# A change to a kernel

A Trainium2 kernel in Tile. Each change is traced through the code before it is run; then its result is given, and at the end why.

## The inputs

The reference program's inputs, by name, type and shape:

~~~text
x: float32 [128, 64, 128]
ctx_1024: float32 [128, 64, 128]
mask_1xS2_if1: int32 [1, 64]
L0_xattn_ln1_g: float32 [128]
L0_xattn_ln1_b: float32 [128]
L0_xattn_w_qkv: float32 [384, 128]
L0_xattn_w_prj1: float32 [128, 128]
L0_xattn_b_prj1: float32 [128]
L0_xattn_ln2_g: float32 [128]
L0_xattn_ln2_b: float32 [128]
L0_xattn_w_q: float32 [128, 128]
L0_xattn_w_kv: float32 [256, 128]
L0_xattn_w_prj2: float32 [128, 128]
L0_xattn_b_prj2: float32 [128]
L0_xattn_ln3_g: float32 [128]
L0_xattn_ln3_b: float32 [128]
L0_xattn_w_fc1: float32 [512, 128]
L0_xattn_b_fc1: float32 [512]
L0_xattn_w_fc2: float32 [128, 512]
L0_xattn_b_fc2: float32 [128]
L1_xattn_norm_w: float32 [128]
L1_xattn_Wq: float32 [128, 128]
L1_xattn_Wkv: float32 [256, 128]
L1_xattn_Wo: float32 [128, 128]
L2_xattn_Wqkv: float32 [128, 384]
L2_xattn_Wo1: float32 [128, 128]
L2_xattn_bo1: float32 [128]
L2_xattn_g1: float32 [128]
L2_xattn_b1: float32 [128]
L2_xattn_Wq: float32 [128, 128]
L2_xattn_Wk: float32 [128, 128]
L2_xattn_Wv: float32 [128, 128]
L2_xattn_Wo2: float32 [128, 128]
L2_xattn_bo2: float32 [128]
L2_xattn_g2: float32 [128]
L2_xattn_b2: float32 [128]
L2_xattn_W1: float32 [128, 512]
L2_xattn_bf1: float32 [512]
L2_xattn_W2: float32 [512, 128]
L2_xattn_bf2: float32 [128]
L2_xattn_g3: float32 [128]
L2_xattn_b3: float32 [128]
L3_xattn_Wqkv: float32 [128, 384]
L3_xattn_bqkv: float32 [384]
L3_xattn_Wos: float32 [128, 128]
L3_xattn_bos: float32 [128]
L3_xattn_Wq: float32 [128, 128]
L3_xattn_bq: float32 [128]
L3_xattn_Wkv: float32 [128, 256]
L3_xattn_bkv: float32 [256]
L3_xattn_Woc: float32 [128, 128]
L3_xattn_boc: float32 [128]
L3_xattn_W1: float32 [128, 512]
L3_xattn_b1: float32 [512]
L3_xattn_W2: float32 [512, 128]
L3_xattn_b2: float32 [128]
~~~

## The kernel

This version passes the check below. Parts that the changes do not touch are left out, as marked.

~~~python
import collections
import types
from contextlib import ExitStack
import numpy as np
import concourse.bass as bass
import concourse.tile as tile
from concourse import mybir
from concourse._compat import with_exitstack
from concourse.masks import make_identity
F32 = mybir.dt.float32
F32R = mybir.dt.float32r
BF16 = mybir.dt.bfloat16
I32 = mybir.dt.int32
AF = mybir.ActivationFunctionType
ALU = mybir.AluOpType
AX = mybir.AxisListType
PSUM = bass.MemoryType.PSUM
P = 128
SEQ = 64
HEADS = 16
HD = 8
NT = 4
GT = NT * P
GB = GT // SEQ
NU = 2
SG = GB // NU
TU = SG * SEQ
NP = HEADS // 2
NPAIR = GB // 2
NC = NP // 2
HID = 512
NC4 = HID // P
SCALE = HD ** -0.5
BIG = 2.0 ** 100
NQ = 4
NK = HEADS // NQ
QUART = P // NK
R_PAD, R_MAX = 0, 49
R_STEP = 11
R_LAST = (3 * NK - 1) * R_STEP
LAG = 3
W_COLS = {
    0: dict(wq1=(0, 128), wk1=(128, 128), wv1=(256, 128), wo1=(384, 128), wq2=(512, 128), wk2=(640, 128),
            wv2=(768, 128), wo2=(896, 128), fc2=(1024, 512)),
    1: dict(wq=(0, 128), wqr=(128, 128), wk=(256, 128), wkr=(384, 128), wv=(512, 128), wo=(640, 128)),
}
W_COLS[2] = W_COLS[3] = W_COLS[0]
W_WIDTH = 1536
W_PUT = {0: ("wq1", "wk1", "wq2", "wk2"), 1: ("wq", "wqr", "wk", "wkr")}
W_PUT[2] = W_PUT[3] = W_PUT[0]
COLS = ["L0_ln1_g", "L0_ln1_b", "L0_ln2_g", "L0_ln2_b", "L0_ln3_g", "L0_ln3_b", "L1_norm_w",
        "L2_g1", "L2_b1", "L2_g2", "L2_b2", "L3_bq1", "L3_bk1", "L3_bq2", "L3_bk2",
        "L3_bv1", "L3_bv2",
        *[f"L{n}_bf1_{c}" for n in (0, 2, 3) for c in range(NC4)]]
B_PUT = ("L3_bq1", "L3_bk1", "L3_bq2", "L3_bk2")
ROWS = ["L0_bo1", "L0_bo2", "L0_bf2", "L2_bo1", "L2_g1", "L2_b1", "L2_bo2", "L2_g2", "L2_b2", "L2_bf2",
        "L2_g3", "L2_b3", "L3_bo1", "L3_bo2", "L3_bf2"]
K_COS, K_SIN, K_CAUSAL, K_WIDTH = 0, 64, 128, 192
VO = HD + 1
VW = 16
BUFS = dict(
    m=3, s=1, w=1, st=3, mv=3, rstd=3, xn=2, hT=3, ctx=3, t=2, mx=2, d=2, mt=2, ms=2, e=4, a=2, rs=2, o=2, oT=2,
    bv=1, mask_t=1, qk=4,
    n=1, qx=3, kx=2, v=3, mr=4,
)
LAID_OUT = ("n", "qx", "kx", "v", "mr")
IN_TURN = [kind for kind in BUFS if kind != "m"]
class Buf:
    def __init__(self, kind=None):
        self.kind, self.writers, self.readers, self.users, self.t = kind, [], [], set(), None
class Part:
    def __init__(self, engine, us, run, block, form):
        self.engine, self.us, self.run, self.block, self.form = engine, us, run, block, form
        self.before, self.after = set(), []
class Plan:
    AFTER = dict(PE=0.3, DVE=0.15, ACT=0.15, POOL=0.15, SP=0.1)
    SWITCH, SAME, HURRY, HOLD_UP, DMA_LAG, KB_US, PERIOD = 0.15, 3.0, 12.0, 0.4, 2.2, 230.0, 11.0
    def __init__(self):
        self.parts, self.block = [], 0
    def add(self, engine, us, run, reads=(), writes=(), fresh=(), form=None, kb=0, hurry=False):
        p = Part(engine, us, run, self.block, form)
        p.fresh, p.kb, p.hurry = tuple(fresh), kb, hurry
        for b in reads:
            p.before.update(b.writers)
        for b in writes:
            p.before.update(b.writers, b.readers)
        for b in reads:
            b.readers.append(p)
        for b in writes:
            if b.readers:
                b.writers, b.readers = [], []
            b.writers.append(p)
        for b in (*reads, *writes):
            if b.kind:
                b.users.add(p)
        p.before.discard(p)
        for q in p.before:
            q.after.append(p)
        self.parts.append(p)
        return p
    def length(self, p):
        return p.us + (self.DMA_LAG + p.kb / self.KB_US if p.engine == "SP" else 0.0)
    def order(self):
# ... lines 104 to 109 left out
        turn = {}
# ... lines 111 to 121 left out
        turn = dict.fromkeys(turn, 0)
# ... lines 123 to 127 left out
        def begin_at(p):
            at = p.ready
            for kind, n in p.need.items():
                if p.turn.get(kind, turn.get(kind)) != turn.get(kind) or len(free[kind]) < n:
                    return None
                at = max(at, *free[kind][:n])
            return at
        while len(out) < len(self.parts):
            started, later = False, []
            for engine in list(queues):
# ... lines 138 to 177 left out
                for q in p.after:
                    q.waits -= 1
                    q.ready = max(q.ready, end + (self.AFTER[engine] if q.engine != engine or engine == "SP" else 0.0))
                    if not q.waits:
                        queues.setdefault(q.engine, []).append(q)
                out.append(p)
                started = True
            if not started:
                assert later, "the plan is stuck"
                now = min(later)
        self.span = now
        return out
@with_exitstack
def kernel_body(ctx, tc, x, ctxT, mask, w0, w1, w2, w3, f0, f2, f3, cols, rows, consts, factors, out):
    nc = tc.nc
    ng = x.shape[0] // GT
    cp = ctx.enter_context(tc.tile_pool(name="const", bufs=1))
    pools = {}
    for kind, n in BUFS.items():
        if kind in LAID_OUT:
            continue
        space = {"space": PSUM} if kind in ("m", "s", "w") else {}
        pools[kind] = ctx.enter_context(tc.tile_pool(name=f"p_{kind}", bufs=n, **space))
    def make(b, shape, dtype, name):
        b.t = pools[b.kind].tile(shape, dtype, tag=b.kind, name=name)
        return b.t
    ps = ctx.enter_context(tc.tile_pool(name="ps", bufs=1, space=PSUM))
    averages = ps.tile([P, GT], F32, tag="averages", name="averages")
    x_dram = x.rearrange("(g t p) d -> g p t d", t=NT, p=P)
    out_dram = out.rearrange("(g t p) d -> g p t d", t=NT, p=P)
    xs = [cp.tile([P, NT, P], F32, tag=f"x{g}", name=f"x{g}") for g in range(ng)]
    col_sb = cp.tile([P, len(COLS)], F32, tag="cols", name="col_sb")
    col_put = cp.tile([P, len(B_PUT)], F32, tag="col_put", name="col_put")
    row_sb = cp.tile([P, len(ROWS) * P], F32, tag="rows", name="row_sb")
    const_sb = cp.tile([P, K_WIDTH], F32, tag="consts", name="const_sb")
    mask_i = cp.tile([P, SEQ], I32, tag="mask_i", name="mask_i")
    ws = [cp.tile([P, W_WIDTH], F32, tag=f"w{i}", name=f"w{i}") for i in range(2)]
    w_put = [cp.tile([P, 4, P], F32, tag=f"wp{i}", name=f"wp{i}") for i in range(2)]
    f_high, f_low = (cp.tile([P, HID], F32R, tag=f"f_{t}", name=f"f_{t}") for t in ("high", "low"))
    ident = cp.tile([P, P], F32, tag="ident", name="ident")
    ident_b = cp.tile([P, P], BF16, tag="ident_b", name="ident_b")
    nhalf = cp.tile([P, NT], F32, tag="nhalf", name="nhalf")
    wide = cp.tile([P, BUFS["kx"] + BUFS["qx"], NQ, GT], F32, tag="wide", name="wide")
    vbds = [cp.tile([P, NPAIR, HEADS, 2, VO], F32, tag=f"v{i}", name=f"v{i}") for i in range(BUFS["v"])]
    ones = cp.tile([P, 2 * NQ * SEQ], BF16, tag="ones", name="ones")
    minus = cp.tile([P, SEQ], BF16, tag="minus", name="minus")
    minus_row = cp.tile([P, 1], F32, tag="minus_row", name="minus_row")
    mrs = [cp.tile([P, NQ, TU], BF16, tag=f"mr{i}", name=f"mr{i}") for i in range(BUFS["mr"])]
    pad = cp.tile([P, SEQ], F32, tag="pad", name="pad")
    pad_neg = cp.tile([P, SEQ], BF16, tag="pad_neg", name="pad_neg")
    self_sees = cp.tile([P, SEQ], F32, tag="self_sees", name="self_sees")
    plan = Plan()
    add = plan.add
    X = [Buf() for _ in range(ng)]
    W, WP = [Buf(), Buf()], [Buf(), Buf()]
    F, COL, COLP, CONST, MASKI, IDENT, IDENTB, PADS = (Buf() for _ in range(8))
    ROW = {name: Buf() for name in ROWS}
    MASKS = {"causal": Buf(), "self": Buf(), None: None, "cross": PADS}
    def wt(n, name):
        start, width = W_COLS[n][name]
        return ws[n % 2][:, start:start + width]
    def wp(n, name):
        return w_put[n % 2][:, W_PUT[n].index(name)]
    def load_weights(n):
        w, to = (w0, w1, w2, w3)[n], ws[n % 2]
        width, at = w.shape[1], 0
        for name, (start, cols_in) in W_COLS[n].items():
            if name.startswith("wo"):
                for h in range(2):
                    nc.sync.dma_start(
                        to[h * SEQ:(h + 1) * SEQ, start:start + P],
                        bass.AP(
                            tensor=w.tensor, offset=w.offset + at + h * P,
                            ap=[[VW * width, HEADS // 2], [width, HD], [1, P]],
                        ),
                    )
                at += 2 * P
            else:
                nc.sync.dma_start(to[:, start:start + cols_in], w[:, at:at + cols_in])
                at += cols_in
    def put_weights(n, name):
        w = wt(n, name).rearrange("p (k h d) -> p k d h", k=NK, d=HD)
        to = wp(n, name).rearrange("p (k d h) -> p k d h", k=NK, d=HD)
        if name.startswith("wq"):
            nc.vector.tensor_scalar(to, w, SCALE, None, ALU.mult)
        else:
            nc.vector.tensor_copy(to, w)
    def plan_weights(n):
        add("SP", 1.0, lambda: load_weights(n), writes=[W[n % 2]], kb=700)
        for name in W_PUT[n]:
            add("DVE", 0.3, lambda name=name: put_weights(n, name), [W[n % 2]], [WP[n % 2]])
    def put_rows(to, of, width, per_head=True):
        step = of.ap[0][0]
        for k in range(NK):
            nc.sync.dma_start(to[k * QUART:(k + 1) * QUART], bass.AP(
                tensor=of.tensor, offset=of.offset + (k * QUART * step if per_head else 0),
                ap=[[step, HD], [HD * step if per_head else 0, NQ], [1, width]],
            ))
    def plan_mlp_weights(n):
        fc = Buf("xn")
        def load():
            nc.sync.dma_start(make(fc, [P, HID], F32, "fc"), {0: f0, 2: f2, 3: f3}[n])
        def terms():
            nc.vector.tensor_copy(f_high, fc.t)
            nc.vector.tensor_tensor(f_low, fc.t, f_high.bitcast(F32), ALU.subtract)
        add("SP", 0.09, load, writes=[fc], fresh=[fc], kb=256)
        add("DVE", 1.2, terms, [fc], [F])
    def col(name):
        i = COLS.index(name)
        return col_sb[:, i:i + 1]
    def row(name):
        i = ROWS.index(name)
        return row_sb[:, i * P:(i + 1) * P].unsqueeze(1).to_broadcast([P, NT, P])
# ... lines 291 to 293 left out
    masks = {
        (name, side): cp.tile([P, SEQ], BF16, tag=f"{name}_{side}", name=f"{name}_{side}")
        for name in ("causal", "self") for side in "qk"
    }
    def plan_mask(name, sees, reads):
        mt_, pm = Buf("mask_t"), Buf("m")
        def lay_out():
            m = make(mt_, [P, 2, SEQ], F32, "mask_t")
            nc.vector.tensor_scalar(m, sees.unsqueeze(1).to_broadcast([P, 2, SEQ]), 1.0, BIG, ALU.subtract, ALU.mult)
            nc.vector.tensor_copy(masks[name, "q"], m[:, 0, :])
        def turn():
            nc.tensor.transpose(make(pm, [P, P], F32, "pm"), mt_.t.rearrange("p e k -> p (e k)"), ident)
        add("DVE", 0.5, lay_out, reads, [mt_, MASKS[name]], [mt_])
        add("PE", 0.3, turn, [mt_, IDENT], [pm], [pm])
        add("DVE", 0.3, lambda: nc.vector.tensor_copy(masks[name, "k"], pm.t[:, 0:SEQ]), [pm], [MASKS[name]])
    def lay_out_pads():
        nc.vector.tensor_copy(pad, mask_i)
        nc.vector.tensor_scalar(pad_neg, pad, 1.0, BIG, ALU.subtract, ALU.mult)
        nc.vector.tensor_mul(self_sees, causal, pad)
    def plan_normalized(g, eps, rms=False):
        xg = xs[g]
        st, mv, rstd, xn = Buf("st"), Buf("mv"), Buf("rstd"), Buf("xn")
        def stats(ts):
            if ts[0] == 0:
                make(st, [P, NT, 6], F32, "st")
            for t in ts:
                nc.vector.bn_stats(st.t[:, t, :], xg[:, t, :])
        def gathered():
            make(mv, [P, NT, 2], F32, "mv")
            for t in range(NT):
                nc.vector.bn_aggr(mv.t[:, t, :], st.t[:, t, :])
        def spread():
            r = make(rstd, [P, NT], F32, "rstd")
            if rms:
                nc.gpsimd.tensor_tensor(r, mv.t[:, :, 0], mv.t[:, :, 0], ALU.mult)
                nc.gpsimd.tensor_tensor(r, r, mv.t[:, :, 1], ALU.add)
                nc.gpsimd.tensor_scalar(r, r, eps, None, ALU.add)
            else:
                nc.gpsimd.tensor_scalar(r, mv.t[:, :, 1], eps, None, ALU.add)
            nc.gpsimd.tensor_tensor(r, r, nhalf, ALU.pow)
        def scaled(ts):
            if ts[0] == 0:
                make(xn, [P, NT, P], F32, "xn")
            for t in ts:
                r = rstd.t[:, t:t + 1]
                if rms:
                    nc.vector.tensor_scalar(xn.t[:, t, :], xg[:, t, :], r, None, ALU.mult)
                else:
                    nc.vector.tensor_scalar(xn.t[:, t, :], xg[:, t, :], mv.t[:, t, 0:1], r, ALU.subtract, ALU.mult)
# ... lines 343 to 348 left out
        return xn
    def plan_transposed(src, reads, dst, evacuate):
        pt = Buf("m")
        def turn():
            make(pt, [P, NT, P], F32, "pt")
            make(dst, [P, GT], F32, "turned")
            for t in range(NT):
                nc.tensor.transpose(pt.t[:, t, :], src()[:, t, :], ident)
        add("PE", 0.5, turn, [*reads, IDENT], [pt], [pt, dst], "full")
        add("ACT", 0.68, lambda: evacuate(dst.t, pt.t.rearrange("p t d -> p (t d)")), [pt], [dst])
    def plan_affine(g, xn, gain, bias):
        xg = xs[g]
        add("POOL", 1.28, lambda: nc.gpsimd.tensor_tensor(xg, xn.t, row(gain), ALU.mult), [xn, ROW[gain]], [X[g]])
        add("POOL", 1.28, lambda: nc.gpsimd.tensor_tensor(xg, xg, row(bias), ALU.add), [ROW[bias]], [X[g]])
    def plan_hidden(s, g, out_bias, kind="hT"):
        xg = xs[g]
        norm = s["norm"]
# ... lines 366 to 368 left out
        src, reads, xn = (lambda: xg), [X[g]], None
# ... lines 370 to 374 left out
        hT = Buf(kind)
# ... lines 376 to 380 left out
            add("POOL", 1.28, lambda: nc.gpsimd.tensor_tensor(xg, xg, row(out_bias), ALU.add), [ROW[out_bias]], [X[g]])
        return hT
    def in_sequences(a):
        return a.rearrange("p (b k) -> p b k", b=GB)
    def tokens_of(b):
        return slice(b * SEQ, (b + 1) * SEQ)
    def plan_operand(side, both, n, w, wr, src, bias=None, pad_by=None):
        a, b, r = Buf("m"), Buf("m"), Buf("t")
        to = lambda: both.t[:, side]
        def project(out, w, i, first=False):
            if first and i == 0:
                for pm in (a, b) if wr is not None else (a,):
                    make(pm, [P, GT], F32, "pm")
                if side == 0:
                    make(both, [P, 2, GT], F32, "qk")
                if wr is not None:
                    make(r, [P, GT], F32, "t")
            half = slice(i * TU, (i + 1) * TU)
            nc.tensor.matmul(out.t[:, half], w, src.t[:, half], start=True, stop=True)
        mine = Buf()
        done = lambda: both.users.add(plan.parts[-1])
        fresh = [a, *([both] if side == 0 else []), *([b, r] if wr is not None else [])]
        for i in range(2):
            add("PE", 0.48, lambda i=i: project(a, w, i, True), [src, WP[n % 2]], [a, r, both], [] if i else fresh, "full")
        if wr is not None:
            for i in range(2):
                add("PE", 0.48, lambda i=i: project(b, wr, i), [src, WP[n % 2]], [b, r], form="full")
            add("DVE", 0.7, lambda: nc.vector.tensor_tensor(
                in_sequences(to()), in_sequences(a.t), rope_cos, ALU.mult), [a, CONST], [mine])
            done()
            add("DVE", 0.7, lambda: nc.vector.tensor_tensor(
                in_sequences(r.t), in_sequences(b.t), rope_sin, ALU.mult), [b, CONST], [r])
            add("POOL", 1.28, lambda: nc.gpsimd.tensor_tensor(to(), to(), r.t, ALU.add), [r], [mine])
        elif pad_by is not None:
            add("DVE", 0.7, lambda: nc.vector.tensor_tensor(
                in_sequences(to()), in_sequences(a.t), by_seq(pad_by), ALU.mult), [a, PADS], [mine])
        elif bias is not None:
            add("ACT", 0.7, lambda: nc.scalar.activation(to(), a.t, AF.Identity, bias=bias), [a, COLP], [mine])
        else:
            add("ACT", 0.6, lambda: nc.scalar.copy(to(), a.t), [a], [mine])
        done()
        return mine
    counts = dict(kx=0, qx=0, v=0, mr=0)
    def next_of(kind):
        i = counts[kind] % BUFS[kind]
        counts[kind] += 1
        return i
    def plan_spread(both, k, q):
        kx, qx, placed = Buf("kx"), Buf("qx"), Buf()
        def place():
            i, j = next_of("kx"), BUFS["kx"] + next_of("qx")
            kx.t, qx.t = wide[:, i], wide[:, j]
            row = wide.ap[0][0]
            for h in range(NQ):
                to = bass.AP(
                    tensor=wide.tensor, offset=wide.offset + h * row + i * NQ * GT + h * GT,
                    ap=[[NQ * row, QUART], [(j - i) * NQ * GT, 2], [1, GT]],
                )
                nc.sync.dma_start(to, both.t[h::NQ])
        add("SP", 2.2, place, [k, q, both], [placed, kx, qx], [kx, qx], kb=512)
        return kx, qx
    def quarter(k, rows=QUART):
        return slice(k * QUART, k * QUART + rows)
    def mask_steps(mask, side, to, kp):
        for i in range(2):
            k = 2 * kp + i
            for c in range(2):
                out = to[c * SEQ:(c + 1) * SEQ, i]
                if mask == "cross":
                    one = quarter(k, 1)
                    keys = pad_neg[one].unsqueeze(1).to_broadcast([1, 2 * NQ, SEQ])
                    pair = (ones[one, 0:SEQ], keys) if side == 0 else (pad_neg[one], ones[one])
                else:
                    half = slice(i * SEQ, (i + 1) * SEQ)
                    m = masks[mask, "qk"[side]][half].unsqueeze(1).to_broadcast([SEQ, 2 * NQ, SEQ])
                    pair = ident_b[half, half], m
                yield out, pair[0], pair[1], True, False
    def score_steps(f, kp, to):
        if f.mask:
            yield from mask_steps(f.mask, 0, to, kp)
        for t in range(2):
            for i in range(2):
                k = 2 * kp + i
                for c in range(2):
                    tokens = tokens_of(SG * f.u + 2 * t + c)
                    yield (to[c * SEQ:(c + 1) * SEQ, i, t], f.both.t[quarter(k), 1, tokens],
                           f.kx.t[quarter(k), :, tokens], not f.mask, t == 1 or not f.mask)
# ... lines 468 to 483 left out
    def plan_pair(new, old):
        for step in range(2):
# ... lines 486 to 526 left out
                add("DVE", 1.25, lambda sc=sc, kn=kn: nc.vector.tensor_reduce(
                    new.mx.t[:, :, 2 * kn:2 * kn + 2].rearrange("p t k h -> p k t h"), sc.t, AX.X, ALU.max
                ), [sc], [new.mx], hurry=True)
            if old:
                plan.block = old.block
                add("ACT", 1.02, lambda sw=sw, ko=ko: nc.scalar.activation(
                    old.es[ko].t.rearrange("p i h n q -> p (i h n q)"), sw.t.rearrange("p i h n q -> p (i h n q)"), AF.Exp
                ), [sw], [old.es[ko]], hurry=True)
        if new:
            plan.block = new.block
            plan_maxima(new)
        if old:
            plan.block = old.block
            plan_averages(old)
    def plan_maxima(f):
        d, mt, pmx, ms = Buf("d"), Buf("mt"), Buf("m"), Buf("ms")
        def split():
            make(mt, [P, NU, NK, 3, NQ], BF16, "mt")
            make(d, [P, NU, NK, NQ], F32, "d")
            to = [mt.t[:, :, :, i] for i in range(3)]
            nc.gpsimd.tensor_copy(to[0], f.mx.t)
            nc.gpsimd.tensor_tensor(d.t, f.mx.t, to[0], ALU.subtract)
            nc.gpsimd.tensor_copy(to[1], d.t)
            nc.gpsimd.tensor_tensor(to[2], d.t, to[1], ALU.subtract)
        def turn():
            make(pmx, [3 * HEADS, NU, P], BF16, "pmx")
            make(ms, [3 * HEADS, TU], BF16, "ms")
            for t in range(NU):
                nc.tensor.transpose(pmx.t[:, t, :], mt.t[:, t].rearrange("p k i h -> p (k i h)"), ident_b)
        def place():
            f.mr.t = mrs[next_of("mr")]
            nc.sync.dma_start(f.mr.t[0:R_LAST + 1:R_STEP], ms.t)
        add("POOL", 1.1, split, [f.mx], [mt, d], [mt, d])
        add("PE", 0.15, turn, [mt, IDENTB], [pmx], [pmx, ms], "maxima")
        add("ACT", 0.37, lambda: nc.scalar.copy(ms.t, pmx.t.rearrange("p t q -> p (t q)")), [pmx], [ms])
        add("SP", 0.7, place, [ms], [f.mr], [f.mr], kb=60)
    def plan_averages(f):
        av, a, at, rs = Buf("n"), Buf("a"), Buf("m"), Buf("rs")
        def average(part):
            if part[0] == 0:
                make(a, [P, GT], F32, "a")
            for i in part:
                for h in range(2):
                    for j in range(4):
                        n = 4 * i + j
                        v = n % 2 * NP + n // 2 % NC * 2 + n // 2 // NC
                        k = n // NQ
                        nc.tensor.matmul(
                            averages[j * 32:j * 32 + 2 * VO, (2 * i + h) * SEQ:(2 * i + h + 1) * SEQ],
                            f.vbd.t[:, 2 * f.u + h, v].rearrange("p c d -> p (c d)"), f.es[k // 2].t[:, k % 2, h, n % NQ],
                            start=True, stop=True,
                        )
        def turn():
            make(at, [P, NQ, P], F32, "at")
            make(rs, [P, 2, HEADS], F32, "rs")
            if f.u == 0:
                make(f.o, [P, NT, HEADS, HD], F32, "o")
            for i in range(NQ):
                nc.tensor.transpose(at.t[:, i], a.t[:, i * P:(i + 1) * P], ident)
        def divide(c):
            by_head = at.t.rearrange("p i (j w) -> p (i j) w", j=4)
            nc.vector.reciprocal(rs.t[:, c], by_head[:, :, c * VO + HD])
            nc.vector.tensor_tensor(
                f.o.t[:, 2 * f.u + c], by_head[:, :, c * VO:c * VO + HD],
                rs.t[:, c].unsqueeze(2).to_broadcast([P, HEADS, HD]), ALU.mult,
            )
        for part in ((0, 1), (2, 3)):
            add("PE", 0.48, lambda part=part: average(part), [*f.es, f.vbd], [av, a], [av, a] if part[0] == 0 else [],
                "averages")
        add("ACT", 0.6, lambda: nc.scalar.copy(a.t, averages), [av], [a])
        add("PE", 0.46, turn, [a, IDENT], [at, f.halves], [at, rs, *([f.o] if f.u == 0 else [])], "full")
        for c in range(2):
            add("DVE", 0.52, lambda c=c: divide(c), [at], [f.o, rs])
        if f.u == NU - 1:
            plan_out(f.s, f.g, f.o)
    def plan_values(s, src):
        pv, vbd = Buf("m"), Buf("v")
        wv = wt(s["layer"], s["wv"])
        def project(part):
            if part[0] == 0:
                make(pv, [P, NPAIR, HEADS, HD], F32, "pv")
                vbd.t = vbds[next_of("v")]
            for i in part:
                u, h = divmod(i, 2)
                for c in range(2):
                    nc.tensor.matmul(
                        pv.t[c * SEQ:(c + 1) * SEQ, i].rearrange("p n d -> p (n d)"),
                        src.t[:, tokens_of(SG * u + 2 * c + h)], wv, start=True, stop=True,
                    )
        def place(c):
            half = slice(c * SEQ, (c + 1) * SEQ)
            nc.scalar.copy(vbd.t[half, :, :, c, 0:HD], pv.t[half])
        for part in ((0, 1), (2, 3)):
            add("PE", 0.44, lambda part=part: project(part), [src, W[s["layer"] % 2]], [pv, vbd],
                [pv, vbd] if part[0] == 0 else [], "columns")
        for c in range(2):
            add("ACT", 0.62, lambda c=c: place(c), [pv], [vbd])
        return vbd
    def plan_close(s, g, po):
        def close():
            nc.vector.tensor_tensor(xs[g], po.t, xs[g], ALU.add)
        add("DVE", 0.7, close, [po], [X[g]])
        if s.get("last"):
            add("SP", 0.09, lambda: nc.sync.dma_start(out_dram[g], xs[g]), [X[g]], kb=256)
    def plan_out(s, g, o):
        oT, po = Buf("oT"), Buf("m")
        wo = wt(s["layer"], s["wo"])
        plan_transposed(lambda: o.t.rearrange("p t n d -> p t (n d)"), [o], oT, lambda to, pt: nc.scalar.copy(to, pt))
        def project(ts):
            if ts[0] == 0:
                make(po, [P, NT, P], F32, "po")
            for t in ts:
                nc.tensor.matmul(po.t[:, t, :], oT.t[:, t * P:(t + 1) * P], wo, start=True, stop=True)
        for ts in ((0, 1), (2, 3)):
            add("PE", 0.48, lambda ts=ts: project(ts), [oT, W[s["layer"] % 2]], [po], [po] if ts[0] == 0 else [], "full")
        plan_close(s, g, po)
    def plan_value_bias(i):
        bv, pb = Buf("bv"), Buf("m")
        def spread():
            nc.vector.tensor_copy(make(bv, [P, P], F32, "bv"), col(f"L3_bv{i}").to_broadcast([P, P]))
        def fold():
            b = ROWS.index(f"L3_bo{i}") * P
            nc.vector.tensor_tensor(row_sb[:, b:b + P], row_sb[:, b:b + P], pb.t, ALU.add)
        add("DVE", 0.3, spread, [COL], [bv], [bv])
        add("PE", 0.5, lambda: nc.tensor.matmul(
            make(pb, [P, P], F32, "pb"), bv.t, wt(3, f"wo{i}"), start=True, stop=True), [bv, W[1]], [pb], [pb], "full")
        add("DVE", 0.4, fold, [pb], [ROW[f"L3_bo{i}"]])
    def plan_attention(s, g):
        n, src = s["layer"], None
        if s["cross"]:
            src = Buf("ctx")
            add("SP", 0.09, lambda: nc.sync.dma_start(
                make(src, [P, GT], F32, "ctx"), ctxT[:, g * GT:(g + 1) * GT]), writes=[src], fresh=[src], kb=256)
        hT = plan_hidden(s, g, s.get("bo"))
        src = src or hT
        turned = lambda name: wp(n, s[name]) if name in s else None
        bias = lambda name: col_put[:, B_PUT.index(s[name]):B_PUT.index(s[name]) + 1] if name in s else None
        o, halves, both = Buf("o"), Buf(), Buf("qk")
        k = plan_operand(0, both, n, wp(n, s["wk"]), turned("wkr"), src, bias("bk"), pad if s["mask"] == "cross" else None)
        q = plan_operand(1, both, n, wp(n, s["wq"]), turned("wqr"), hT, bias("bq"))
        kx, qx = plan_spread(both, k, q)
        vbd = plan_values(s, src)
        block = plan.block
        given = [MASKS[s["mask"]], IDENTB] if s["mask"] else []
        for u in range(NU):
            f = types.SimpleNamespace(
                s=s, g=g, u=u, block=block, mask=s["mask"], both=both, kx=kx, qx=qx, vbd=vbd, o=o, halves=halves,
                given=[k, q, *given], mx=Buf("mx"), mr=Buf("mr"), es=[Buf("e"), Buf("e")],
            )
            halves_on.append(f)
            plan_pair(f, halves_on.popleft() if len(halves_on) > LAG else None)
    halves_on = collections.deque()
    def finish_attention():
        while halves_on:
            plan_pair(None, halves_on.popleft())
    def plan_mlp(s, g):
        n = s["layer"]
        hT = plan_hidden(s, g, s["bf2"], "t")
        high, low, po = Buf("hT"), Buf("ctx"), Buf("m")
        fc2 = wt(n, "fc2")
        def terms():
            make(high, [P, GT], F32R, "high")
            make(low, [P, GT], F32R, "low")
            nc.vector.tensor_copy(high.t, hT.t)
            nc.vector.tensor_tensor(low.t, hT.t, high.t.bitcast(F32), ALU.subtract)
        add("DVE", 1.3, terms, [hT], [high, low], [high, low])
        hs, parts = [Buf("e"), Buf("e")], []
        for i, h in enumerate(hs):
            pm = Buf("sw"[i])
            def first(i=i, pm=pm, h=h):
                make(pm, [P, 2, GT], F32, "pm")
                make(h, [P, 2, GT], F32, "h")
                for c in range(2):
                    at = (2 * i + c) * P
                    for j, (f, b) in enumerate(((f_low, high), (f_high, low), (f_high, high))):
                        nc.tensor.matmul(pm.t[:, c], f[:, at:at + P], b.t, start=j == 0, stop=j == 2)
            add("PE", 1.42, first, [high, low, F], [pm, h], [pm, h], "full")
            for c in range(2):
                parts.append(Buf())
                add("ACT", 0.7, lambda i=i, c=c, pm=pm, h=h: nc.scalar.activation(
                    h.t[:, c], pm.t[:, c], s["act"], bias=col(f"L{n}_bf1_{2 * i + c}")), [pm], [parts[-1]])
                h.users.add(plan.parts[-1])
        def second(k):
            if k == 0:
                make(po, [P, NT, P], F32, "po")
            for t in range(NT):
                nc.tensor.matmul(
                    po.t[:, t, :], hs[k // 2].t[:, k % 2, t * P:(t + 1) * P], fc2[:, k * P:(k + 1) * P],
                    start=k == t == 0, stop=k == NC4 - 1 and t == NT - 1,
                )
        for k in range(NC4):
            add("PE", 0.92, lambda k=k: second(k), [parts[k], W[n % 2]], [po], [po] if k == 0 else [], "full")
            hs[k // 2].users.add(plan.parts[-1])
        def close():
            nc.vector.tensor_tensor(xs[g], po.t, xs[g], ALU.add)
        add("DVE", 0.7, close, [po], [X[g]])
        if s.get("last"):
            add("SP", 0.09, lambda: nc.sync.dma_start(out_dram[g], xs[g]), [X[g]], kb=256)
    first = dict(wq="wq1", wk="wk1", wv="wv1", wo="wo1", cross=False)
    second = dict(wq="wq2", wk="wk2", wv="wv2", wo="wo2", cross=True)
    stages = [
        dict(layer=0, **first, norm="ln", eps=1e-5, g="L0_ln1_g", b="L0_ln1_b", mask="causal", bo="L0_bo1"),
        dict(layer=0, **second, norm="ln", eps=1e-5, g="L0_ln2_g", b="L0_ln2_b", mask=None, bo="L0_bo2"),
        dict(layer=0, act=AF.Gelu, norm="ln", eps=1e-5, g="L0_ln3_g", b="L0_ln3_b", bf2="L0_bf2", last=False),
        dict(layer=1, wq="wq", wqr="wqr", wk="wk", wkr="wkr", wv="wv", wo="wo", cross=True, rope=True,
             norm="rms", eps=1e-6, g="L1_norm_w", mask=None),
        dict(layer=2, **first, norm=None, mask="self", bo="L2_bo1"),
        dict(layer=2, **second, norm="post", eps=1e-5, g="L2_g1", b="L2_b1", mask="cross", bo="L2_bo2"),
        dict(layer=2, act=AF.Gelu, norm="post", eps=1e-5, g="L2_g2", b="L2_b2", bf2="L2_bf2", last=False),
        dict(layer=3, **first, norm="post_ln", post_eps=1e-6, eps=1e-6, g="L2_g3", b="L2_b3", mask=None,
             bq="L3_bq1", bk="L3_bk1", bo="L3_bo1"),
        dict(layer=3, **second, norm="ln", eps=1e-6, mask=None,
             bq="L3_bq2", bk="L3_bk2", bo="L3_bo2"),
        dict(layer=3, act=AF.Gelu_apprx_tanh, norm="ln", eps=1e-6, bf2="L3_bf2", last=True),
    ]
    stages = stages[STAGES]
    stages[-1]["last"] = True
    make_identity(nc, ident)
    nc.gpsimd.memset(nhalf, -0.5)
    nc.vector.tensor_copy(ident_b, ident)
    nc.gpsimd.memset(ones, 1.0)
    for m in mrs:
        nc.gpsimd.memset(m, 0.0)
    nc.vector.memset(averages, 0.0)
    for i in range(BUFS["kx"] + BUFS["qx"]):
        (nc.gpsimd if i % 2 else nc.vector).memset(wide[:, i], 0.0)
    for v in vbds:
        nc.gpsimd.memset(v, 0.0)
        for c in range(2):
            nc.gpsimd.memset(v[c * SEQ:(c + 1) * SEQ, :, :, c, HD:VO], 1.0)
    plan.block = -2
    add("SP", 0.09, lambda: nc.sync.dma_start(xs[0], x_dram[0]), writes=[X[0]], kb=256)
    add("SP", 0.09, lambda: nc.sync.dma_start(col_sb, cols), writes=[COL], kb=60)
    plan_weights(stages[0]["layer"])
    plan.block = -1
    nc.vector.tensor_reduce(minus_row, ident[:, 0:R_LAST + 1:R_STEP], AX.X, ALU.add)
    nc.vector.tensor_scalar(minus, minus_row.to_broadcast([P, SEQ]), -1.0, None, ALU.mult)
    def load_constants():
        nc.sync.dma_start(const_sb[:, K_CAUSAL:], consts[:, K_CAUSAL:K_WIDTH])
        put_rows(const_sb[:, K_COS:K_CAUSAL], consts[:, K_COS:K_CAUSAL], K_CAUSAL, False)
        nc.sync.dma_start(mask_i, mask.to_broadcast([P, SEQ]))
        i = COLS.index(B_PUT[0])
        put_rows(col_put, cols[:, i:i + len(B_PUT)], len(B_PUT))
    def scale_bias():
        for i in (0, 2):
            nc.vector.tensor_scalar(col_put[:, i:i + 1], col_put[:, i:i + 1], SCALE, None, ALU.mult)
    add("SP", 0.5, load_constants, writes=[CONST, MASKI, COLP], kb=200)
    add("DVE", 0.4, scale_bias, [COLP], [COLP])
    plan_mask("causal", causal, [CONST])
    plan.block = 1
    add("SP", 0.09, lambda: nc.sync.dma_start(row_sb, rows.to_broadcast([P, len(ROWS) * P])), writes=list(ROW.values()), kb=960)
    plan.block = 6
    add("DVE", 0.6, lay_out_pads, [CONST, MASKI], [PADS])
    plan_mask("self", self_sees, [PADS])
    block = 1
    for n, s in enumerate(stages):
        if n and stages[n - 1]["layer"] != s["layer"]:
            plan.block = block - 6
            plan_weights(s["layer"])
        if s["layer"] == 3 and "act" not in s and not s["cross"]:
            plan.block = block - 2
            for i in (1, 2):
                plan_value_bias(i)
        if "act" in s:
            finish_attention()
            plan.block = block - 3
            plan_mlp_weights(s["layer"])
        for g in range(ng):
            if n == 0 and g:
                plan.block = block - 2
                add("SP", 0.09, lambda g=g: nc.sync.dma_start(xs[g], x_dram[g]), writes=[X[g]], kb=256)
            plan.block = block
            (plan_mlp if "act" in s else plan_attention)(s, g)
            block += 1
    finish_attention()
    for p in plan.order():
        p.run()
STAGES = slice(None)
def _tail(a):
    return a.reshape(NC4, P, -1).transpose(1, 0, 2).reshape(P, -1)
def _turned(w):
    return w.reshape(HEADS, 2, HD // 2, -1)[:, ::-1].reshape(P, -1)
def _by_half(w):
    out = np.zeros((NU, NC, 2, VW, w.shape[1]), w.dtype)
    out[:, :, :, :HD] = w.reshape(NU, NC, 2, HD, -1)
    return out.reshape(NU, P, -1).transpose(1, 0, 2).reshape(P, -1)
def _by_head_of_pair():
    return np.arange(P).reshape(2, NC, 2, HD).transpose(2, 1, 0, 3).reshape(-1)
def _constants():
    f = np.float32
    half = HD // 2
# ... lines 818 to 822 left out
    causal = np.tile(np.tril(np.ones((SEQ, SEQ), f)), (2, 1))
    spread = np.zeros((P, NU, 2 * NC, VW), f)
# ... lines 825 to 828 left out
def _factors():
    one, minus_one = 0x3F80, 0xBF80
    keys = np.zeros((P, 2, TU), np.uint16)
    for e in range(2):
        keys[R_MAX + 3 * e:R_MAX + 3 * e + 3, e] = minus_one
    queries = np.zeros((P, TU), np.uint16)
    queries[R_PAD] = one
    return np.ascontiguousarray(np.concatenate([keys.reshape(P, -1), queries], axis=1)).view(np.float32)
def _arrays(inputs):
    a = {k: np.asarray(v) for k, v in inputs.items()}
    L = [{k[len(f"L{n}_xattn_"):]: v for k, v in a.items() if k.startswith(f"L{n}_xattn_")} for n in range(4)]
    cat = lambda *parts: np.ascontiguousarray(np.concatenate(parts, axis=1))
    wv = lambda w: w[:, _by_head_of_pair()]
    wo = _by_half
# ... lines 843 to 877 left out
def _program(arrays):
    import concourse.bacc as bacc
    nc = bacc.Bacc("TRN2", target_bir_lowering=False, num_devices=1)
    args = [
        nc.dram_tensor(f"in_{k}_dram", v.shape, mybir.dt.from_np(v.dtype), kind="ExternalInput").ap()
        for k, v in arrays.items()
    ]
    args.append(nc.dram_tensor("out_0_dram", arrays["x"].shape, F32, kind="ExternalOutput").ap())
    with tile.TileContext(nc) as tc, tc.manual_schedule():
        kernel_body(tc, *args)
    return nc
def kernel(**inputs):
    from concourse.bass_utils import run_bass_kernel_spmd as run
    arrays = _arrays(inputs)
    nc = _program(arrays)
    r = run(nc, [{f"in_{k}_dram": v for k, v in arrays.items()}], core_ids=[0])
    return r.results[0]["out_0_dram"].reshape(inputs["x"].shape)
~~~

## The check

Each version is built for the chip and then run in the instruction-level simulator with its race detector on. The run must end, and the outputs must be finite and agree with the reference within bounds. A version can fail by a data race, a semaphore race, a deadlock, NaN or inf, wrong values, a read of memory that it has not written, or a refusal by the build. The simulator fills memory that was never written with NaN and refuses most reads of bytes that still belong to an earlier tile. Tile gives a tile its slot at its first write; tiles of one tag take their slots in the order in which the code first writes them, while other ready work may be reordered; a deadlock over slots is found when the kernel is built. The race detector takes semaphore waits and drains, with what follows from them, as order. Queue order serves between TensorE's matmuls and transposes, except in the row-tile case below; on another engine it does not order a compute instruction's write after an earlier compute instruction's read, whatever the distance. It also counts as data races, when nothing orders them, two engines on one PSUM bank and 32-partition quadrant, reads included; two matmuls from different row tiles of one tiling mode into one bank and quadrant; and two Pool instructions in which different Q7 cores both read or both write the same 16 partitions, the cores being counted from each operand's start partition. A wait on an engine's compute instruction covers its earlier compute instructions. Most reads of SBUF or PSUM bytes last written under another tensor's name are refused, padding included.

## Change 1, to the kernel above

~~~diff
--- before.py
+++ after.py
@@ -56,14 +56,15 @@
 ROWS = ["L0_bo1", "L0_bo2", "L0_bf2", "L2_bo1", "L2_g1", "L2_b1", "L2_bo2", "L2_g2", "L2_b2", "L2_bf2",
         "L2_g3", "L2_b3", "L3_bo1", "L3_bo2", "L3_bf2"]
 K_COS, K_SIN, K_CAUSAL, K_WIDTH = 0, 64, 128, 192
-VO = HD + 1
+VO = 32
+SUM_STEP = 16
 VW = 16
 BUFS = dict(
-    m=3, s=1, w=1, st=3, mv=3, rstd=3, xn=2, hT=3, ctx=3, t=2, mx=2, d=2, mt=2, ms=2, e=4, a=2, rs=2, o=2, oT=2,
-    bv=1, mask_t=1, qk=4,
-    n=1, qx=3, kx=2, v=3, mr=4,
+    m=4, s=1, w=1, st=3, mv=3, rstd=3, xn=2, hT=3, ctx=3, t=2, mx=2, d=2, mt=2, ms=2, e=4, a=2, sums=2, rates=1, oT=2,
+    bv=1, mask_t=1, qk=5,
+    qx=3, kx=2, v=2, mr=4,
 )
-LAID_OUT = ("n", "qx", "kx", "v", "mr")
+LAID_OUT = ("qx", "kx", "v", "mr")
 IN_TURN = [kind for kind in BUFS if kind != "m"]
 class Buf:
     def __init__(self, kind=None):
@@ -201,12 +202,11 @@
     def make(b, shape, dtype, name):
         b.t = pools[b.kind].tile(shape, dtype, tag=b.kind, name=name)
         return b.t
-    ps = ctx.enter_context(tc.tile_pool(name="ps", bufs=1, space=PSUM))
-    averages = ps.tile([P, GT], F32, tag="averages", name="averages")
     x_dram = x.rearrange("(g t p) d -> g p t d", t=NT, p=P)
     out_dram = out.rearrange("(g t p) d -> g p t d", t=NT, p=P)
     xs = [cp.tile([P, NT, P], F32, tag=f"x{g}", name=f"x{g}") for g in range(ng)]
     col_sb = cp.tile([P, len(COLS)], F32, tag="cols", name="col_sb")
+    col_bv = cp.tile([P, 2], F32, tag="col_bv", name="col_bv")
     col_put = cp.tile([P, len(B_PUT)], F32, tag="col_put", name="col_put")
     row_sb = cp.tile([P, len(ROWS) * P], F32, tag="rows", name="row_sb")
     const_sb = cp.tile([P, K_WIDTH], F32, tag="consts", name="const_sb")
@@ -218,7 +218,7 @@
     ident_b = cp.tile([P, P], BF16, tag="ident_b", name="ident_b")
     nhalf = cp.tile([P, NT], F32, tag="nhalf", name="nhalf")
     wide = cp.tile([P, BUFS["kx"] + BUFS["qx"], NQ, GT], F32, tag="wide", name="wide")
-    vbds = [cp.tile([P, NPAIR, HEADS, 2, VO], F32, tag=f"v{i}", name=f"v{i}") for i in range(BUFS["v"])]
+    vbds = [cp.tile([P, NPAIR, HEADS, VO], F32, tag=f"v{i}", name=f"v{i}") for i in range(BUFS["v"])]
     ones = cp.tile([P, 2 * NQ * SEQ], BF16, tag="ones", name="ones")
     minus = cp.tile([P, SEQ], BF16, tag="minus", name="minus")
     minus_row = cp.tile([P, 1], F32, tag="minus_row", name="minus_row")
@@ -243,12 +243,12 @@
         width, at = w.shape[1], 0
         for name, (start, cols_in) in W_COLS[n].items():
             if name.startswith("wo"):
-                for h in range(2):
+                for i in range(NQ):
                     nc.sync.dma_start(
-                        to[h * SEQ:(h + 1) * SEQ, start:start + P],
+                        to[i::NQ, start:start + P],
                         bass.AP(
-                            tensor=w.tensor, offset=w.offset + at + h * P,
-                            ap=[[VW * width, HEADS // 2], [width, HD], [1, P]],
+                            tensor=w.tensor, offset=w.offset + at + i // 2 * P + i % 2 * NQ * VW * width,
+                            ap=[[VW * width, NQ], [width, HD], [1, P]],
                         ),
                     )
                 at += 2 * P
@@ -561,44 +561,57 @@
         add("ACT", 0.37, lambda: nc.scalar.copy(ms.t, pmx.t.rearrange("p t q -> p (t q)")), [pmx], [ms])
         add("SP", 0.7, place, [ms], [f.mr], [f.mr], kb=60)
     def plan_averages(f):
-        av, a, at, rs = Buf("n"), Buf("a"), Buf("m"), Buf("rs")
+        av = Buf("m")
+        a = f.a
         def average(part):
             if part[0] == 0:
-                make(a, [P, GT], F32, "a")
+                make(av, [P, NQ, P], F32, "av")
+                if f.u == 0:
+                    make(a, [P, NQ, NU, P], F32, "a")
             for i in part:
                 for h in range(2):
-                    for j in range(4):
-                        n = 4 * i + j
+                    for j in range(NQ):
+                        n = NQ * i + j
                         v = n % 2 * NP + n // 2 % NC * 2 + n // 2 // NC
-                        k = n // NQ
                         nc.tensor.matmul(
-                            averages[j * 32:j * 32 + 2 * VO, (2 * i + h) * SEQ:(2 * i + h + 1) * SEQ],
-                            f.vbd.t[:, 2 * f.u + h, v].rearrange("p c d -> p (c d)"), f.es[k // 2].t[:, k % 2, h, n % NQ],
-                            start=True, stop=True,
+                            av.t[j * VO:(j + 1) * VO, i, h * SEQ:(h + 1) * SEQ],
+                            f.vbd.t[:, 2 * f.u + h, v], f.es[i // 2].t[:, i % 2, h, j], start=True, stop=True,
                         )
-        def turn():
-            make(at, [P, NQ, P], F32, "at")
-            make(rs, [P, 2, HEADS], F32, "rs")
-            if f.u == 0:
-                make(f.o, [P, NT, HEADS, HD], F32, "o")
-            for i in range(NQ):
-                nc.tensor.transpose(at.t[:, i], a.t[:, i * P:(i + 1) * P], ident)
-        def divide(c):
-            by_head = at.t.rearrange("p i (j w) -> p (i j) w", j=4)
-            nc.vector.reciprocal(rs.t[:, c], by_head[:, :, c * VO + HD])
-            nc.vector.tensor_tensor(
-                f.o.t[:, 2 * f.u + c], by_head[:, :, c * VO:c * VO + HD],
-                rs.t[:, c].unsqueeze(2).to_broadcast([P, HEADS, HD]), ALU.mult,
-            )
         for part in ((0, 1), (2, 3)):
-            add("PE", 0.48, lambda part=part: average(part), [*f.es, f.vbd], [av, a], [av, a] if part[0] == 0 else [],
-                "averages")
-        add("ACT", 0.6, lambda: nc.scalar.copy(a.t, averages), [av], [a])
-        add("PE", 0.46, turn, [a, IDENT], [at, f.halves], [at, rs, *([f.o] if f.u == 0 else [])], "full")
-        for c in range(2):
-            add("DVE", 0.52, lambda c=c: divide(c), [at], [f.o, rs])
+            add("PE", 0.48, lambda part=part: average(part), [*f.es, f.vbd], [av, a],
+                [av, *([a] if f.u == 0 else [])] if part[0] == 0 else [], "averages")
+        add("ACT", 0.6, lambda: nc.scalar.copy(a.t[:, :, f.u], av.t), [av], [a])
         if f.u == NU - 1:
-            plan_out(f.s, f.g, f.o)
+            plan_out(f.s, f.g, a)
+    def plan_divided(a):
+        oT, sums, rates, inverse, divided = Buf("oT"), Buf("sums"), Buf("rates"), Buf(), Buf()
+        rows = lambda t: t.rearrange("p i u t -> p (i u t)")
+        def gather():
+            nc.sync.dma_start(make(sums, [P, GT // HD], F32, "sums"), rows(a.t)[2::SUM_STEP])
+        def scatter():
+            nc.sync.dma_start(rows(a.t)[2::SUM_STEP], sums.t)
+        def spread():
+            make(rates, [P, NQ, NU, P], F32, "rates")
+            for c in range(2):
+                nc.sync.dma_start(
+                    rows(rates.t)[c::4], rows(a.t)[2 + c * SUM_STEP::VO].unsqueeze(1).to_broadcast([NQ, HD, NQ * TU]))
+        def divide(u):
+            nc.gpsimd.tensor_tensor(a.t[:, :, u], a.t[:, :, u], rates.t[:, :, u], ALU.mult)
+        def place():
+            make(oT, [P, 2, TU], F32, "oT")
+            for c in range(2):
+                nc.sync.dma_start(oT.t[:, c], a.t[c::4].rearrange("p i u t -> p i (u t)"))
+        def add_a(*args, **kw):
+            add(*args, **kw)
+            a.users.add(plan.parts[-1])
+        add("SP", 0.7, gather, [a], [sums], [sums], kb=32)
+        add("DVE", 0.55, lambda: nc.vector.reciprocal(sums.t, sums.t), [sums], [sums])
+        add_a("SP", 0.7, scatter, [sums], [inverse], kb=32)
+        add_a("SP", 1.3, spread, [inverse], [rates], [rates], kb=256)
+        for u in range(NU):
+            add_a("POOL", 1.28, lambda u=u: divide(u), [rates], [divided])
+        add_a("SP", 1.3, place, [divided], [oT], [oT], kb=256)
+        return oT
     def plan_values(s, src):
         pv, vbd = Buf("m"), Buf("v")
         wv = wt(s["layer"], s["wv"])
@@ -615,7 +628,7 @@
                     )
         def place(c):
             half = slice(c * SEQ, (c + 1) * SEQ)
-            nc.scalar.copy(vbd.t[half, :, :, c, 0:HD], pv.t[half])
+            nc.scalar.copy(vbd.t[half, :, :, c::4], pv.t[half])
         for part in ((0, 1), (2, 3)):
             add("PE", 0.44, lambda part=part: project(part), [src, W[s["layer"] % 2]], [pv, vbd],
                 [pv, vbd] if part[0] == 0 else [], "columns")
@@ -628,26 +641,26 @@
         add("DVE", 0.7, close, [po], [X[g]])
         if s.get("last"):
             add("SP", 0.09, lambda: nc.sync.dma_start(out_dram[g], xs[g]), [X[g]], kb=256)
-    def plan_out(s, g, o):
-        oT, po = Buf("oT"), Buf("m")
+    def plan_out(s, g, a):
+        oT, po = plan_divided(a), Buf("m")
         wo = wt(s["layer"], s["wo"])
-        plan_transposed(lambda: o.t.rearrange("p t n d -> p t (n d)"), [o], oT, lambda to, pt: nc.scalar.copy(to, pt))
         def project(ts):
             if ts[0] == 0:
                 make(po, [P, NT, P], F32, "po")
             for t in ts:
-                nc.tensor.matmul(po.t[:, t, :], oT.t[:, t * P:(t + 1) * P], wo, start=True, stop=True)
+                u, c = divmod(t, 2)
+                nc.tensor.matmul(po.t[:, t, :], oT.t[:, c, u * P:(u + 1) * P], wo, start=True, stop=True)
         for ts in ((0, 1), (2, 3)):
             add("PE", 0.48, lambda ts=ts: project(ts), [oT, W[s["layer"] % 2]], [po], [po] if ts[0] == 0 else [], "full")
         plan_close(s, g, po)
     def plan_value_bias(i):
         bv, pb = Buf("bv"), Buf("m")
         def spread():
-            nc.vector.tensor_copy(make(bv, [P, P], F32, "bv"), col(f"L3_bv{i}").to_broadcast([P, P]))
+            nc.vector.tensor_copy(make(bv, [P, P], F32, "bv"), col_bv[:, i - 1:i].to_broadcast([P, P]))
         def fold():
             b = ROWS.index(f"L3_bo{i}") * P
             nc.vector.tensor_tensor(row_sb[:, b:b + P], row_sb[:, b:b + P], pb.t, ALU.add)
-        add("DVE", 0.3, spread, [COL], [bv], [bv])
+        add("DVE", 0.3, spread, [COLP], [bv], [bv])
         add("PE", 0.5, lambda: nc.tensor.matmul(
             make(pb, [P, P], F32, "pb"), bv.t, wt(3, f"wo{i}"), start=True, stop=True), [bv, W[1]], [pb], [pb], "full")
         add("DVE", 0.4, fold, [pb], [ROW[f"L3_bo{i}"]])
@@ -661,7 +674,7 @@
         src = src or hT
         turned = lambda name: wp(n, s[name]) if name in s else None
         bias = lambda name: col_put[:, B_PUT.index(s[name]):B_PUT.index(s[name]) + 1] if name in s else None
-        o, halves, both = Buf("o"), Buf(), Buf("qk")
+        a, both = Buf("a"), Buf("qk")
         k = plan_operand(0, both, n, wp(n, s["wk"]), turned("wkr"), src, bias("bk"), pad if s["mask"] == "cross" else None)
         q = plan_operand(1, both, n, wp(n, s["wq"]), turned("wqr"), hT, bias("bq"))
         kx, qx = plan_spread(both, k, q)
@@ -670,7 +683,7 @@
         given = [MASKS[s["mask"]], IDENTB] if s["mask"] else []
         for u in range(NU):
             f = types.SimpleNamespace(
-                s=s, g=g, u=u, block=block, mask=s["mask"], both=both, kx=kx, qx=qx, vbd=vbd, o=o, halves=halves,
+                s=s, g=g, u=u, block=block, mask=s["mask"], both=both, kx=kx, qx=qx, vbd=vbd, a=a,
                 given=[k, q, *given], mx=Buf("mx"), mr=Buf("mr"), es=[Buf("e"), Buf("e")],
             )
             halves_on.append(f)
@@ -747,13 +760,12 @@
     nc.gpsimd.memset(ones, 1.0)
     for m in mrs:
         nc.gpsimd.memset(m, 0.0)
-    nc.vector.memset(averages, 0.0)
     for i in range(BUFS["kx"] + BUFS["qx"]):
         (nc.gpsimd if i % 2 else nc.vector).memset(wide[:, i], 0.0)
     for v in vbds:
         nc.gpsimd.memset(v, 0.0)
         for c in range(2):
-            nc.gpsimd.memset(v[c * SEQ:(c + 1) * SEQ, :, :, c, HD:VO], 1.0)
+            nc.gpsimd.memset(v[c * SEQ:(c + 1) * SEQ, :, :, 2 + c * SUM_STEP:3 + c * SUM_STEP], 1.0)
     plan.block = -2
     add("SP", 0.09, lambda: nc.sync.dma_start(xs[0], x_dram[0]), writes=[X[0]], kb=256)
     add("SP", 0.09, lambda: nc.sync.dma_start(col_sb, cols), writes=[COL], kb=60)
@@ -767,6 +779,9 @@
         nc.sync.dma_start(mask_i, mask.to_broadcast([P, SEQ]))
         i = COLS.index(B_PUT[0])
         put_rows(col_put, cols[:, i:i + len(B_PUT)], len(B_PUT))
+        i = COLS.index("L3_bv1")
+        for k in range(NQ):
+            nc.sync.dma_start(col_bv[k::NQ], cols[k * QUART:(k + 1) * QUART, i:i + 2])
     def scale_bias():
         for i in (0, 2):
             nc.vector.tensor_scalar(col_put[:, i:i + 1], col_put[:, i:i + 1], SCALE, None, ALU.mult)
~~~

### Trace

1. The diff, hunk by hunk.
 - Constants: `VO` goes from 9 to 32 and `SUM_STEP = 16` is new. In `BUFS`, m is 4, qk 5, v 2, `sums=2`, `rates=1`; `n`, `o` and `rs` go.
 - The `averages` PSUM tile and its memset go; `col_bv` [128,2] is new.
 - `vbds` become [128,4,16,32].
 - `load_weights` places `wo` rows with step 4.
 - `plan_averages` writes `av` (tag m) and copies into `a` [128,4,2,128]; `turn` and `divide` go.
 - `plan_divided` is new, with gather, reciprocal, scatter, spread, Pool multiply and place.
 - `plan_values`, `plan_out`, `plan_value_bias`, `plan_attention`, the `vbds` memsets and `load_constants` follow the new layout.

2. PSUM banks. An m tile is 512 fp32, one bank, so m takes 4. In the MLP, s and w hold `[P, 2, GT]`, 4096 bytes, two banks each. The sum is 4+2+2 = 8, and the former separate `averages` bank is gone. The Trainium skill's PSUM page gives 8 banks per partition, so this fits exactly.

3. SBUF growth per partition: v goes from 3×4608 to 2×8192 (+2560), a from 2×2048 to 2×4096 (+4096), `qk` +4096, `rates` +4096, `sums` +512, `o` −4096, `rs` −256. That is about +11 KiB. The total depends on `ng`.

4. Value layout. `nc.scalar.copy(vbd.t[half, :, :, c::4], pv.t[half])` puts d of side c at column 4d+c: for c=0 columns 0,4,…,28, for c=1 columns 1,5,…,29. Both operands are [64,4,16,8]. The memset puts 1.0 in column 2 (c=0, partitions 0..63) and column 18 (c=1, partitions 64..127). Every other column stays 0 from `memset(v, 0.0)`. Neither 2 nor 18 is 0 or 1 modulo 4, so the data copies do not touch the ones.

5. Averages. For i=0, h=0, j=0 the output is `av.t[0:32, 0, 0:64]`; for i=2, h=1, j=1 it is partitions 32:64, columns 64:128 of block 2; for i=3, h=1, j=3 it is partitions 96:128. Together the 32 matmuls cover all 128 partitions and 512 columns, each with `start=True, stop=True`. A later `first_mm` clears bits but no data, so nothing is lost. The ACT copy of [128,4,128] then fills `a.t[:, :, f.u]` wholly, for u=0 and u=1. Every byte of `a` is written before `gather`, which comes after both halves because it reads `a`, whose writers include both copies.

6. What rows does `a` hold? Partition 32j+4d+c holds numerators; 32j+2 and 32j+18 hold sums; all other partitions equal to 2 or 3 modulo 4 hold zeros. `rows(a.t)[2::SUM_STEP]` takes partitions 2,18,34,…,114, eight rows of 1024, or 8192 elements; `sums` is [128,64], also 8192. The reciprocal therefore runs on sums only, with no division by zero. `scatter` puts them back in the same order. The chain gather, reciprocal, scatter is carried by `sums`, then scatter to spread by `inverse`.

7. Spread. For c=0, `rows(rates.t)[c::4]` names partitions 0,4,8,…,124; for c=1, partitions 1,5,…,125. The source for c=0 is partitions 2,34,66,98 and for c=1 partitions 18,50,82,114, each repeated HD=8 times, so 4×8×1024 = 32×1024 elements. Row 4(8j+d)+c receives the inverse of block j, side c, which is the correct rate. The loop is `for c in range(2)`, so only 64 of the 128 partitions of `rates` are written.

8. Does anything read the other 64? The reader is `nc.gpsimd.tensor_tensor(a.t[:, :, u], a.t[:, :, u], rates.t[:, :, u], ALU.mult)`. Its partition dimension is the full `:`, so it reads `rates` on partitions 2,3,6,7,…,126,127 too. Who wrote those bytes? `make(rates, [P, NQ, NU, P], F32, "rates")` only names the tile; no memset of `rates` stands in the setup block or in `plan_divided`, and the pool `p_rates` has a single user. With `rates=1` the first attention group meets the slot with those partitions never written, for u=0 already. The suspicion stands: the multiply consumes unwritten memory, which the simulator has filled with NaN.

9. Is that harmless because the rows go unused? `place` takes `a.t[c::4]` for c=0,1, so rows 2 and 3 modulo 4 never reach `oT`, and the next use of that `a` slot is overwritten fully by the ACT copies. The output would then be finite and right. Yet the read itself takes place, and, were it let through, the product 0×NaN would be a NaN written into `a`. The check names a read of memory not written as a failure in itself, so the disuse of the rows does not save it.

10. `oT` and `wo`. `place` takes 32 source rows m=8j+d, each giving 4 runs of 256, into `oT` partition 4m+i. `load_weights` fills `to[i::NQ]` from half `i//2`, block `i%2*4+j`, with rows d. By `_by_half` that is head (i//2)·8+(i%2)·4+j = 4i+j = n, which matches `n = NQ * i + j`. For i=0, j=0 it is head 0; for i=3, j=3 head 15. `project` with t=3 has u=1, c=1 and reads `oT.t[:, 1, 128:256]`. This agrees with the half and side indexing in `plan_values`.

11. `col_bv[k::NQ]` receives `cols[32k:32k+32]`: partition 4m+k gets entry 32k+m, which is head 4k+j, d, the same order as `wo`. `spread` now reads COLP, whose writers include `load_constants`, so the write is ahead. How `_arrays` packs the column is left out.

12. Slots: with v=2, values of group g wait for the averages of half 2g−3 (group g−2, u=1), which do not need values of g, so the printed dependences give no cycle. Every part touching `a` is in its `users`, either through `reads`/`writes` or `add_a`. `order` is partly left out, so the exact schedule is not shown.

13. Pool hazards: the two `divide(u)` calls all start at partition 0, with disjoint free ranges, so each Q7 core keeps its own 16 partitions, as the Trainium skill's GPSIMD page assigns them. PSUM operands do not occur there. No race arises.

14. Weighing. Layout, banks and heads agree. The one certain fault is the full-partition Pool multiply over a `rates` tile of which half the partitions are never written; it is met in the first attention group on every schedule. The forecast is a refused read of unwritten memory; a NaN report on the way is the nearest alternative name for the same event, and a pass would need that read to go unnoticed.

Verdict before the run: it reads memory that it has not written, or goes out of bounds (chance of passing: 7 in 100).

### Result

The version read memory that it had not written, or went out of bounds.

~~~text
RuntimeError: Attempt to read data for sbuf tensor rates_1128 (id: 151) accessed memory that's partially uninitialized
~~~

## Trying a fix

Steps 7 to 9 of the trace found this fault: rates_1128 is the tile whose partitions equal to 2 or 3 modulo 4 the spread never writes, and the full-partition Pool multiply reads them. Letting the spread fill all four residues supplies them without a memset or a further planned part.

~~~diff
--- before.py
+++ after.py
@@ -593,7 +593,8 @@
         def spread():
             make(rates, [P, NQ, NU, P], F32, "rates")
-            for c in range(2):
+            for c in range(4):
                 nc.sync.dma_start(
-                    rows(rates.t)[c::4], rows(a.t)[2 + c * SUM_STEP::VO].unsqueeze(1).to_broadcast([NQ, HD, NQ * TU]))
+                    rows(rates.t)[c::4],
+                    rows(a.t)[2 + c % 2 * SUM_STEP::VO].unsqueeze(1).to_broadcast([NQ, HD, NQ * TU]))
         def divide(u):
             nc.gpsimd.tensor_tensor(a.t[:, :, u], a.t[:, :, u], rates.t[:, :, u], ALU.mult)
~~~

Four DMAs of 32 rows write all 128 partitions of rates before the multiply. Rows 2 and 3 modulo 4 of a then hold zeros or products of finite inverses, and place never takes them. No space and no planned part is added, so the planned order stays. The run stopped at the first such multiply, so the remaining risk is a race or a value error further on, in place, the wo layout or the value bias, though the recount of those agrees. Chance of passing: 80 in 100.

The patched version passed the check.

The pass confirms that filling all 128 partitions of `rates` removes the refused read, and shows no second fault; the patched version was not run on a chip. The patch cures the fault: the unwritten read is gone. It costs two more DMAs for each `spread`; the multiply reads the rows they write, but nothing from those rows reaches `oT`. The `kb=256` no longer matches the doubled bytes. By the code, clearing a lasting `rates` tile once in the setup block should also do.

## Why change 1 failed

The rule that decides is the check's own: a Pool multiply's read of unwritten memory fails, whether or not the result is used.

Before the change the same pattern was covered. The averages matmuls wrote `2 * VO`, 18, of every 32 partitions, and `nc.scalar.copy(a.t, averages)` read all 128, but `nc.vector.memset(averages, 0.0)` had filled the rest. `rates` came without such a fill.

On a chip the stale rows would do no harm by the code (not run): `divide` works row by row, `place` takes only `a.t[c::4]` for c = 0 and 1, and the ACT copies overwrite the whole of `a` at its next use. Only the checker objects.

The trace in hindsight. Steps 7 and 8 decided it: 64 rows written, 128 read. Two statements are false.

Step 11, "whose writers include `load_constants`": `scale_bias` both reads and writes COLP, so `add` resets the list and only `scale_bias` remains a writer. The order still holds, since `scale_bias` itself comes after `load_constants`.

Step 9, "the product 0×NaN": true of 56 of the 64 unwritten rows. Partitions 2, 18, …, 114, eight rows, hold inverse sums after `scatter`; their product would be NaN all the same.

The result settles step 9's doubt: an unused row does not excuse the read. Steps 11 and 12 left `_arrays` and `order` open; the patched version's pass supports the layout and slots.

To carry over. When the writes to a new tile may leave some of its bytes out, as a strided partition pattern does here, and a later instruction reads a wider range, count the written bytes against the read ones, and find who initialises the rest under that tile's name.
